# A change to a kernel

A Trainium2 kernel in raw Bass. Each change is traced through the code before it is run; then its result is given, and at the end why.

## The inputs

From the reference program:

~~~python
kernel_name = 'mk_gnn_resnorm_d4_gnn_r8_2c6a7d'
~~~

The reference program's inputs, by name, type and shape:

~~~text
x: float32 [12500, 32]
src: int32 [400000]
dst: int32 [400000]
edge_attr_2: float32 [400000, 2]
edge_attr_3: float32 [400000, 3]
edge_attr_5: float32 [400000, 5]
edge_weight: float32 [400000]
edge_weight1: float32 [400000, 1]
L0_gnn_W: float32 [6, 8, 8]
L1_gnn_weight: float32 [4, 4, 32, 32]
L2_gnn_g: float32 [32, 96]
L2_gnn_mu: float32 [3, 2]
L2_gnn_sigma: float32 [3, 2]
L2_gnn_root: float32 [32, 32]
L2_gnn_bias: float32 [32]
L3_gnn_w1: float32 [1, 64]
L3_gnn_b1: float32 [64]
L3_gnn_w2: float32 [64, 384]
L3_gnn_b2: float32 [384]
~~~

## The kernel

This version passes the check below. Parts that the changes do not touch are left out, as marked.

~~~python
import concourse.bass as bass
from concourse import mybir
from contextlib import ExitStack
import math
F32 = mybir.dt.float32
I32 = mybir.dt.int32
U32 = mybir.dt.uint32
ALU = mybir.AluOpType
ACT = mybir.ActivationFunctionType
AX = mybir.AxisListType
N, E = 12500, 400000
P = 128
TP = E // P
NP, NJ = 125, 100
T = 25
BODY = 5
IT = TP // (T * BODY)
NB, BL = 640, 625
LN_EPS = 1e-5
C3 = 0.5773502588272095
C6 = 0.40824830532073975
QA = 0.3162277638912201
QB = 0.18257418274879456
QC = 0.3651483654975891
PAD = 2000
NT1 = 3250
IT1 = NT1 // (T * BODY)
BF16 = mybir.dt.bfloat16
class Sem:
    def __init__(self, h):
        self.h, self.base, self.inside, self.per = h, 0, 0, {}
class Val:
    def __init__(self, sem, base, const, loop, lag=0):
        self.sem, self.base, self.const, self.loop, self.lag = sem, base, const, loop, lag
    def before(self):
        return Val(self.sem, self.base, self.const, self.loop, self.lag + 1)
    def at(self, loop, i):
        if self.loop is None:
            return self.base + self.const
        per = self.loop.per[self.sem]
        if loop is self.loop:
            return i * per + (self.base + self.const - per * self.lag)
        return self.base + per * (self.loop.n - 1) + self.const
# ... lines 44 to 54 stand in the diff
class Plan:
    def __init__(self):
        self.ops, self.sems, self.loop = [], [], None
    def sem(self, h):
        s = Sem(h)
        self.sems.append(s)
        return s
    def inc(self, s, n):
        if self.loop:
            s.inside += n
            return Val(s, s.base, s.inside, self.loop)
        s.base += n
# ... lines 67 to 73 stand in the diff
    def end(self):
        L, self.loop = self.loop, None
        for s in self.sems:
            if s.inside:
                L.per[s] = s.inside
                s.base += L.n * s.inside
                s.inside = 0
        self.ops.append(L)
    def now_in(self, s):
        return Val(s, s.base, s.inside, self.loop)
    def now(self, s):
        return Val(s, s.base, 0, None)
    def emit(self, name, e):
        def one(o, loop, i):
            eng, fn, waits, sem, n = o
# ... lines 89 to 95 stand in the diff
            if sem and ins is not None:
                ins.then_inc(sem.h, n)
            elif sem:
                e.sem_inc(sem.h, n)
        for o in self.ops:
            if isinstance(o, Loop):
                if any(x[0] == name for x in o.ops):
                    with e.Fori(0, o.n) as i:
                        for x in o.ops:
                            one(x, o, i)
# ... lines 106 to 112 stand in the diff
        def sb(name, shape, dt=F32):
            return ctx.enter_context(nc.sbuf_tensor("s_" + name, shape, dt))
        pl = Plan()
        def sem(name):
            return pl.sem(ctx.enter_context(nc.semaphore("m_" + name)))
        def dram(name, shape, dt=F32):
            return nc.dram_tensor("d_" + name, shape, dt, kind="Internal").ap()
        scan_d = dram("scan", [E, 32])
        T0_d = dram("t0", [N, 128])
        T1_d = dram("t1", [N * 9, 128])
        T2_d = dram("t2", [N, 96])
# ... lines 124 to 129 stand in the diff
        agg = sb("agg", [P, NJ * 32])
        ta = sb("ta", [P, NJ * 32])
        xr = sb("xr", [P, NT1])
        endi = sb("endi", [P, NJ], U32)
        endb = sb("endb", [P, NJ], U32)
        io125 = sb("io125", [P, 125])
        cnt = sb("cnt", [P, NJ])
        rc = sb("rc", [P, NJ])
        mean = sb("mean", [P, NJ])
        var = sb("var", [P, NJ])
        sd = sb("sd", [P, NJ])
        ident = sb("ident", [P, P])
        mfix = sb("mfix", [P, P])
        ones = sb("ones", [P, P])
        fe = sb("fe", [P, 1], U32)
        tails = sb("tails", [P, 32])
        frow = sb("frow", [P, 32])
        cst = sb("cst", [P, 8])
        mug = sb("mug", [P, 6])
        sgg = sb("sgg", [P, 6])
# ... lines 150 to 156 stand in the diff
                self.at = 0
            def __call__(self, n, dt=F32):
                o = self.at
                self.at += n
                assert self.at <= ARENA, self.at
                v = arena[:, o:o + n]
                return v if dt == F32 else v.bitcast(dt)
        psall = ctx.enter_context(nc.psum_tensor("psall", [P, 4096], F32))
        ps = [psall[:, 512 * i:512 * i + 512] for i in range(8)]
        dv, ac, pe, po = sem("dv"), sem("ac"), sem("pe"), sem("po")
# ... lines 167 to 178 stand in the diff
        s_bg = [sem(f"bg{i}") for i in range(3)]
        s_sc = [sem(f"sc{i}") for i in range(2)]
        for eng, s in (("vector", dv), ("scalar", ac), ("tensor", pe), ("gpsimd", po)):
            pl.op(eng, None, sem=s, n=PAD)
        for s in s_row:
            pl.op("sync", None, sem=s, n=16)
        last = {}
        def V(fn, *waits):
            last["v"] = pl.op("vector", fn, [last.get("v"), *waits], dv)
            return last["v"]
        def A(fn, *waits):
            last["a"] = pl.op("scalar", fn, [last.get("a"), *waits], ac)
            return last["a"]
        def M(fn, *waits):
            return pl.op("tensor", fn, waits, pe)
        def G(fn, *waits):
            last["g"] = pl.op("gpsimd", fn, [last.get("g"), *waits], po)
            return last["g"]
        def D(s, fn, *waits, eng="sync"):
            return pl.op(eng, fn, waits, s, 16)
# ... lines 199 to 203 left out
        def barrier():
            vals = [pl.now(s) for s in pl.sems if s.base]
            for eng in ("sync", "scalar", "vector", "tensor", "gpsimd"):
                pl.op(eng, None, vals)
        def bc(ap, dims):
            return ap.to_broadcast(dims)
# ... lines 210 to 214 left out
        cv = Carve()
        dsti = cv(TP, I32)
        dstf = cv(TP)
        q2 = cv(TP)
        v_dst = D(s_ld, lambda e, i: e.dma_start(dsti, dst_v))
        D(s_ix[0], lambda e, i: e.dma_start(xs[0:NP, :], x_v))
# ... lines 221 to 227 stand in the diff
        small(sgg[:, :], SG.rearrange("k d -> (k d)").rearrange("(o c) -> o c", o=1).to_broadcast([P, 6]))
# ... lines 229 to 236 stand in the diff
        G(lambda e, i: e.iota(pidi[:, :], [[0, 1]], base=TP - 1, channel_multiplier=TP))
        G(lambda e, i: e.memset(ones[:, :], 1.0))
        G(lambda e, i: e.memset(ident[:, :], 0.0))
        G(lambda e, i: e.affine_select(out=ident[:, :], in_=ident[:, :], compare_op=ALU.not_equal, fill=1.0,
                                       base=0, pattern=[[-1, P]], channel_multiplier=1))
        tri = sb("tri", [P, P])
        g_c = G(lambda e, i: e.affine_select(out=tri[:, :], in_=ones[:, :], compare_op=ALU.is_gt, fill=0.0,
                                             base=0, pattern=[[1, P]], channel_multiplier=-1))
        V(lambda e, i: e.tensor_copy(dstf, dsti), v_dst)
        memset(mask[:, 0:1], 0.0)
        V(lambda e, i: e.tensor_tensor(mask[:, 1:TP], dstf[:, 1:TP], dstf[:, 0:TP - 1], ALU.is_equal))
        V(lambda e, i: e.tensor_scalar(q2[:, 0:TP], dstf, dstf[:, 0:1], None, ALU.is_equal))
        fef = sb("fef", [P, 1])
        V(lambda e, i: e.tensor_reduce(fef[:, :], q2[:, 0:TP], AX.X, ALU.add))
        pidf = sb("pidf", [P, 1])
# ... lines 252 to 260 stand in the diff
        CEN = [-1.0, -0.333333283662796, 0.3333333730697632, 1.0]
        v = V(lambda e, i: e.tensor_copy(bff[0:1, :], bfi[0:1, :]), l_bf)
        M(lambda e, i: e.matmul(ps[1][0:NP, 0:512], ones[0:1, 0:NP], bff[0:1, 0:512], start=True, stop=True), v)
        m = M(lambda e, i: e.matmul(ps[2][0:NP, 0:128], ones[0:1, 0:NP], bff[0:1, 512:640], start=True, stop=True))
        barrier()
        cv = Carve()
# ... lines 267 to 272 left out
        blk = [cv(BL, I32) for _ in range(6)]
# ... lines 274 to 288 left out
        for j in range(NJ):
            s = j % 3
            sl = j % 6
            got = pl.op("gpsimd", lambda e, i, j=j, sl=sl: e.indirect_dma_start(
# ... lines 293 to 315 left out
        barrier()
        def buckets():
# ... lines 318 to 369 left out
            barrier()
# ... lines 371 to 384 left out
            hv = hb_.rearrange("p (s b) -> p s b", s=5)
# ... lines 386 to 400 left out
            barrier()
# ... lines 402 to 414 left out
            barrier()
# ... lines 416 to 445 left out
            barrier()
# ... lines 447 to 460 left out
            barrier()
        def table(layer):
            cv = Carve()
            if layer == 3:
# ... lines 465 to 473 left out
                barrier()
# ... lines 475 to 504 left out
            S = {0: 512, 1: 4608, 2: 384}[layer]
# ... lines 506 to 510 left out
            for g in range(25):
# ... lines 512 to 523 left out
                if layer == 1:
                    vs = []
                    for q, (b, m) in enumerate(outs):
                        for a3 in range(3):
                            so = st[s][0:NP].rearrange("p (q a b c o) -> p q a b c o", q=4, a=3, b=3, c=2)[:, q, a3]
# ... lines 529 to 561 left out
            barrier()
        def edges(layer):
# ... lines 564 to 569 left out
            AW = {0: 9, 1: 4, 2: 2, 3: 3}[layer]
            np_, tp_ = (NJ, NT1) if layer == 1 else (P, TP)
            msk = xr if layer == 1 else mask
            at = [cv(T * AW) for _ in range(3)]
            si = [cv(32 * (T + 1)) for _ in range(2)]
            so = [cv(32 * (T + 1)) for _ in range(2)]
            mr = [cv(32 * (T + 1)) for _ in range(2)]
            row = [cv(32 * T) for _ in range(2)]
            siv = [a.rearrange("p (f t) -> p f t", f=32) for a in si]
            sov = [a.rearrange("p (f t) -> p f t", f=32) for a in so]
            mrv = [a.rearrange("p (f t) -> p f t", f=32) for a in mr]
            sit = [a[:, :, 1:T + 1].rearrange("p f t -> p t f") for a in siv]
            for a in (0, 1):
# ... lines 583 to 589 stand in the diff
                off[0] += T * n
# ... lines 591 to 607 stand in the diff
                s1x, sn, Q, bm = tmp(5), tmp(3), tmp(9), tmp(1)
            elif layer == 1:
                B, e1, MK, PR, LH, W4, UU = tmp(8), tmp(4), tmp(6), tmp(12), tmp(4), tmp(4), tmp(2)
                OH = [cv(T * NJ) for _ in range(2)]
                MS = [cv(T * 32) for _ in range(2)]
# ... lines 613 to 657 stand in the diff
                def tt(i, k=k):
                    return i * (T * BODY) + k * T
                if layer == 1:
                    vi = va = D(s_at[s], lambda e, i, s=s, tt=tt: e.dma_start(
                        at[s].bitcast(U32), pay_d.rearrange("(p t) c -> p (t c)", p=P)[:, bass.ds(tt(i) * 4, T * 4)]), free(("g", s)))
                else:
                    vi = D(s_ix[s], lambda e, i, s=s, tt=tt: e.dma_start(
                        idx[s].bitcast(I32), src_v[:, bass.ds(tt(i), T)]), free(("g", s)))
                if layer == 0:
                    for o, w_, a_ in ((0, 1, ew1), (1, 3, ea3), (4, 5, ea5)):
                        va = D(s_at[s], lambda e, i, s=s, tt=tt, o=o, w_=w_, a_=a_: e.dma_start(
                            at[s][:, o * T:(o + w_) * T], a_.rearrange("(p t) d -> p (t d)", p=P)[:, bass.ds(tt(i) * w_, T * w_)]),
                            free(("g", s)))
                elif layer == 2:
# ... lines 672 to 682 stand in the diff
                        bass.IndirectOffsetOnAxis(ap=at[s].bitcast(U32)[:, 4 * t:4 * t + 1] if layer == 1 else idx[s][:, t:t + 1], axis=0)),
                        [vi, free(("g", s))] if t == 0 else [], s_g[layer][s], 16)
# ... lines 685 to 696 stand in the diff
                    w7 = work[:, 0:7 * T * 24].rearrange("p (m t c) -> p m t c", m=7, t=T)
                    w4 = work[:, 7 * T * 24:].rearrange("p (t u m) -> p t u m", t=T, u=8)
                    VV(lambda e, i: e.tensor_copy(s1x[:, :, 0:3], a1), va)
                    VV(lambda e, i: e.tensor_copy(s1x[:, :, 3:5], a1[:, :, 0:2]))
                    VV(lambda e, i: e.tensor_scalar(sn, s1x[:, :, 2:5], -1.0, None, ALU.mult))
                    for o0, st_, f in ((2, 4, 0), (1, 2, 1), (5, 2, 3)):
                        VV(lambda e, i, o0=o0, st_=st_, f=f: e.tensor_scalar(
                            Q[:, :, o0:o0 + st_ + 1:st_], a2[:, :, f:f + 1].to_broadcast([P, T, 2]), QA, None, ALU.mult))
                    VV(lambda e, i: e.tensor_scalar(Q[:, :, 4:5], a2[:, :, 2:3], QC, None, ALU.mult))
                    VV(lambda e, i: e.tensor_scalar(bm, a2[:, :, 2:3], -QB, None, ALU.mult))
                    VV(lambda e, i: e.scalar_tensor_tensor(out=Q[:, :, 0:1], in0=a2[:, :, 4:5], scalar=-QA, in1=bm, op0=ALU.mult, op1=ALU.add))
                    VV(lambda e, i: e.scalar_tensor_tensor(out=Q[:, :, 8:9], in0=a2[:, :, 4:5], scalar=QA, in1=bm, op0=ALU.mult, op1=ALU.add))
# ... lines 709 to 726 left out
                elif layer == 1:
# ... lines 728 to 731 left out
                    Mv = MK.rearrange("p t (d k) -> p (t d) k", d=2)
# ... lines 733 to 769 left out
                elif layer == 2:
                    a2 = att.rearrange("p (t d) -> p t d", d=2)
                    DV = DF.rearrange("p t (k d) -> p t k d", k=3)
                    cb = lambda a: a[:, :].unsqueeze(1).to_broadcast([P, T, 6])
                    VV(lambda e, i: e.tensor_tensor(
                        DV, bm2(a2, 3), mug[:, :].rearrange("p (k d) -> p k d", k=3).unsqueeze(1).to_broadcast([P, T, 3, 2]),
                        ALU.subtract), va)
                    VV(lambda e, i: e.tensor_tensor(DF, DF, DF, ALU.mult))
                    VV(lambda e, i: e.tensor_tensor(DF, DF, cb(sgg), ALU.mult))
                    v = VV(lambda e, i: e.tensor_reduce(GS, DV, AX.X, ALU.add))
                    a = AA(lambda e, i: e.activation(GS, GS, ACT.Exp, scale=-0.5), v)
                    wv = work.rearrange("p (q c) -> p q c", c=32)
                    r = VV(lambda e, i: e.tensor_tensor(
                        wv, g0.rearrange("p t (q c) -> p (t q) c", c=32),
                        GS.rearrange("p t (q o) -> p (t q) o", o=1).to_broadcast([P, 3 * T, 32]), ALU.mult), vg, a)
# ... lines 785 to 889 stand in the diff
                    row[s2][0:np_].rearrange("p (t f) -> p t f", t=T), sov[s2][0:np_, :, 1:T + 1].rearrange("p f t -> p t f"), ACT.Copy),
                    vs, prow)
                release(("so", s2), ar_)
                vr = D(s_row[s2], lambda e, i, s2=s2, tt=tt: e.dma_start(
                    scan_d[0:np_ * tp_, :].rearrange("(p t) f -> p (t f)", p=np_)[:, bass.ds(tt(i) * 32, T * 32)], row[s2][0:np_]), ar_, eng="scalar")
                release(("row", s2), vr)
            for k in range(BODY):
                chunk(k)
            pl.end()
            last.clear()
            barrier()
            w = None
            if layer != 1:
# ... lines 903 to 917 left out
            if layer == 2:
                V(lambda e, i: e.tensor_tensor(r3(agg), r3(agg), bj(rc), ALU.mult), w)
                V(lambda e, i: e.tensor_tensor(xs[0:NP, :], agg[0:NP, :], xr[0:NP, 0:NJ * 32], ALU.add))
            else:
                V(lambda e, i: e.tensor_tensor(xs[0:NP, :], xs[0:NP, :], agg[0:NP, :], ALU.add), w)
            V(lambda e, i: e.tensor_reduce(mean[0:NP, :], r3(xs), AX.X, ALU.add))
            V(lambda e, i: e.tensor_scalar(mean[0:NP, :], mean[0:NP, :], 1.0 / 32, None, ALU.mult))
            V(lambda e, i: e.tensor_tensor(r3(xs), r3(xs), bj(mean), ALU.subtract))
            V(lambda e, i: e.tensor_tensor(ta[0:NP, :], xs[0:NP, :], xs[0:NP, :], ALU.mult))
            V(lambda e, i: e.tensor_reduce(var[0:NP, :], r3(ta), AX.X, ALU.add))
            v = V(lambda e, i: e.tensor_scalar(var[0:NP, :], var[0:NP, :], 1.0 / 32, LN_EPS, ALU.mult, ALU.add))
            a = A(lambda e, i: e.activation(sd[0:NP, :], var[0:NP, :], ACT.Sqrt), v)
            V(lambda e, i: e.reciprocal(sd[0:NP, :], sd[0:NP, :]), a)
            v = V(lambda e, i: e.tensor_tensor(r3(xs), r3(xs), bj(sd), ALU.mult))
# ... lines 932 to 938 stand in the diff
            edges(layer)
            if stages == layer:
                break
        blk_ = ctx.enter_context(nc.Block())
        for name in ("sync", "scalar", "vector", "tensor", "gpsimd"):
            def run(e, name=name):
                pl.emit(name, e)
# ... lines 946 to 950 left out
def kernel(**inputs):
# ... lines 952 to 956 left out
    for name in _INS:
        a = _np.ascontiguousarray(inputs[name])
        arrays[f"in_{name}"] = a
        args.append(nc.dram_tensor(f"in_{name}", a.shape, mybir.dt.from_np(a.dtype), kind="ExternalInput").ap())
    args.append(nc.dram_tensor("out_x", (N, 32), F32, kind="ExternalOutput").ap())
# ... lines 962 to 964 left out
~~~

## The check

Each version is built for the chip and then run in the instruction-level simulator with its race detector on. The run must end, and the outputs must be finite and agree with the reference within bounds. A version can fail by a data race, a semaphore race, a deadlock, NaN or inf, wrong values, a read of memory that it has not written, or a refusal by the build. The simulator fills memory that was never written with NaN and refuses most reads of bytes that still belong to an earlier tile. The race detector takes semaphore waits and drains, with what follows from them, as order. Queue order serves between TensorE's matmuls and transposes, except in the row-tile case below; on another engine it does not order a compute instruction's write after an earlier compute instruction's read, whatever the distance. It also counts as data races, when nothing orders them, two engines on one PSUM bank and 32-partition quadrant, reads included; two matmuls from different row tiles of one tiling mode into one bank and quadrant; and two Pool instructions in which different Q7 cores both read or both write the same 16 partitions, the cores being counted from each operand's start partition. A wait on an engine's compute instruction covers its earlier compute instructions. Most reads of SBUF or PSUM bytes last written under another tensor's name are refused, padding included.

## Change 1, to the kernel above

~~~diff
--- before.py
+++ after.py
@@ -44,11 +44,9 @@
 class Late:
     def __init__(self, found, key):
         self.found, self.key = found, key
-    @property
-    def sem(self):
-        return self.found[self.key].sem
-    def at(self, loop, i):
-        return self.found[self.key].before().at(loop, i)
+    def vals(self):
+        got = self.found[self.key]
+        return [v.before() for v in (got if isinstance(got, list) else [got])]
 class Loop:
     def __init__(self, n):
         self.n, self.ops, self.per = n, [], {}
@@ -67,7 +65,14 @@
         return Val(s, s.base, 0, None)
     def op(self, eng, fn, waits=(), sem=None, n=1):
         v = self.inc(sem, n) if sem else None
-        (self.loop.ops if self.loop else self.ops).append((eng, fn, [w for w in waits if w], sem, n))
+        flat, todo = [], list(waits)
+        while todo:
+            w = todo.pop(0)
+            if isinstance(w, (list, tuple)):
+                todo = list(w) + todo
+            elif w:
+                flat.append(w)
+        (self.loop.ops if self.loop else self.ops).append((eng, fn, flat, sem, n))
         return v
     def begin(self, n):
         self.loop = Loop(n)
@@ -89,7 +94,8 @@
             if eng != name:
                 return
             for w in waits:
-                e.wait_ge(w.sem.h, w.at(loop, i))
+                for v in (w.vals() if isinstance(w, Late) else [w]):
+                    e.wait_ge(v.sem.h, v.at(loop, i))
             if name == "gpsimd" and loop is not None and waits:
                 e.sem_inc(self.pool.h, 1)
             ins = fn(e, i) if fn else None
@@ -106,7 +112,7 @@
             else:
                 one(o, None, None)
 def gnn_kernel(nc, x, src, dst, ea2, ea3, ea5, ew, ew1, W0, W1, G2, MU, SG, ROOT, BIAS, w1, b1, w2, b2, out,
-               dbg=None, stages=9):
+               begin=0, stages=9):
     ctx = ExitStack()
     with ctx:
         ctx.enter_context(nc.allow_non_contiguous_dma(reason="small strided loads of weights and block heads"))
@@ -124,6 +130,8 @@
         T3_d = dram("t3", [N, 48])
         pay_d = dram("pay", [P * NT1, 4], U32)
         til_d = dram("til", [NT1])
+        ea3_d = dram("ea3", [P, (TP + T) * 3])
+        ew_d = dram("ew", [P, TP + T])
         cle_d = dram("cle", [N + 1])
         mask = sb("mask", [P, TP])
         xs = sb("x", [P, NJ * 32])
@@ -150,7 +158,7 @@
         biasg = sb("biasg", [P, 32])
         wb = sb("wb", [98, 64])
         w2a = sb("w2a", [65, 384])
-        ARENA = 34200
+        ARENA = 34700
         arena = sb("arena", [P, ARENA])
         class Carve:
             def __init__(self):
@@ -167,12 +175,14 @@
         pl.pool = sem("idle")
         s_ld = sem("ld")
         s_ld2 = sem("ld2")
+        s_cp = sem("cp")
         s_fx = sem("fx")
         s_fi = sem("fi")
         s_st = [sem(f"st{i}") for i in range(2)]
         s_ix = [sem(f"ix{i}") for i in range(3)]
         s_at = [sem(f"at{i}") for i in range(3)]
         s_ng = sem("ng")
+        s_dr = [sem(f"dr{i}") for i in range(3)]
         s_row = [sem(f"row{i}") for i in range(2)]
         s_out = sem("out")
         s_g = [[sem(f"g{l}_{i}") for i in range(3)] for l in range(4)]
@@ -221,7 +231,9 @@
         bfi = cv(NB, I32)
         bff = cv(NB)
         l_bf = D(s_ix[1], lambda e, i: e.dma_start(bfi[0:1, :], dst.rearrange("(a b) -> b a", a=NB)[0:1, :]))
-        n_small = 0
+        for d_, s_, w_ in ((ea3_d, ea3.rearrange("(p t) d -> p (t d)", p=P), 3), (ew_d, ew.rearrange("(p t) -> p t", p=P), 1)):
+            D(s_cp, lambda e, i, d_=d_, s_=s_, w_=w_: e.dma_start(d_[:, 0:TP * w_], s_), eng="scalar")
+            D(s_cp, lambda e, i, d_=d_, s_=s_, w_=w_: e.dma_start(d_[:, TP * w_:(TP + T) * w_], s_[:, 0:T * w_]), eng="scalar")
         def small(dst_ap, src_ap):
             D(s_ix[2], lambda e, i: e.dma_start(dst_ap, src_ap), eng="scalar")
         small(mug[:, :], MU.rearrange("k d -> (k d)").rearrange("(o c) -> o c", o=1).to_broadcast([P, 6]))
@@ -229,8 +241,10 @@
         small(biasg[:, :], BIAS.rearrange("(o c) -> o c", o=1).to_broadcast([P, 32]))
         small(wb[96:97, :], w1)
         small(wb[97:98, :], b1.rearrange("(o c) -> o c", o=1))
-        small(w2a[0:64, :], w2)
-        small(w2a[64:65, :], b2.rearrange("(o c) -> o c", o=1))
+        for r_, q_ in ((w2a[0:64, :], w2), (w2a[64:65, :], b2.rearrange("(o c) -> o c", o=1))):
+            small(r_[:, 0:128], q_[:, 0:128])
+            small(r_[:, 128:384].rearrange("p (u m) -> p u m", u=8)[:, :, 0:24], q_[:, 192:384].rearrange("p (u m) -> p u m", u=8))
+            small(r_[:, 128:384].rearrange("p (u m) -> p u m", u=8)[:, :, 24:32], q_[:, 128:192].rearrange("p (u m) -> p u m", u=8))
         nidi = sb("nidi", [P, NJ], I32)
         g_nid = G(lambda e, i: e.iota(nidi[:, :], [[1, NJ]], base=0, channel_multiplier=NJ))
         pidi = sb("pidi", [P, 1], I32)
@@ -252,9 +266,9 @@
         V(lambda e, i: e.tensor_copy(pidf[:, :], pidi[:, :]), g_c)
         V(lambda e, i: e.tensor_scalar(fef[:, :], fef[:, :], float(-TP), pidf[:, :], ALU.add, ALU.add))
         V(lambda e, i: e.tensor_copy(fe[:, :], fef[:, :]))
-        dg = sb("dg", [P, P])
-        v = V(lambda e, i: e.tensor_scalar(dg[:, :], ident[:, :], dstf[:, 0:1], None, ALU.mult))
-        m = M(lambda e, i: e.matmul(ps[0][:, 0:P], ones[:, :], dg[:, :], start=True, stop=True), v)
+        dg = cv(P)
+        v = V(lambda e, i: e.tensor_scalar(dg, ident[:, :], dstf[:, 0:1], None, ALU.mult))
+        m = M(lambda e, i: e.matmul(ps[0][:, 0:P], ones[:, :], dg, start=True, stop=True), v)
         V(lambda e, i: e.tensor_scalar(mfix[:, :], ps[0][:, 0:P], dstf[:, TP - 1:TP], None, ALU.is_equal), m)
         V(lambda e, i: e.tensor_tensor(mfix[:, :], mfix[:, :], tri[:, :], ALU.mult))
         h3 = 2.0 / 3.0
@@ -583,7 +597,7 @@
                 memset(mrv[a][:, :, 0:1], 0.0)
                 memset(so[a], 0.0)
             work = cv({0: 7 * T * 24 + T * 32, 1: T * 128, 2: T * 96, 3: 0}[layer]) if layer < 3 else None
-            sm = cv({0: 600, 1: 1400, 2: 400, 3: 1200}[layer])
+            sm = ta[:, 0:3200] if layer == 3 else cv({0: 600, 1: 1400, 2: 400}[layer])
             off = [0]
             def tmp(n):
                 o = off[0]
@@ -591,17 +605,15 @@
                 assert off[0] <= sm.shape[1], off
                 return sm[:, o:o + T * n].rearrange("p (t c) -> p t c", t=T)
             if layer == 3:
-                HS = [cv(P * T) for _ in range(2)]
+                HS = [cv(P * T), agg[:, :], xr[:, 0:P * T]]
                 dr = [h[96:98] for h in HS]
                 R5 = [cv(5 * 384) for _ in range(2)]
-                Gm = cv(T * 72)
-                M0 = cv(5 * 8 * 16)
-                M1 = cv(5 * 8 * 8)
-                M2 = cv(3 * 5 * 8 * 24)
-                MO = cv(120)
-                S10 = cv(40)
-                pp = cv(T * 24 * 2)
-                for a in (0, 1):
+                Gm = [cv(T * 96) for _ in range(3)]
+                G0 = [cv(T * 16) for _ in range(3)]
+                YS = [cv(T * 20) for _ in range(3)]
+                M2 = [cv(2 * 5 * 8 * 32) for _ in range(2)]
+                M2c = cv(5 * 8 * 32)
+                for a in range(3):
                     memset(dr[a], 1.0)
                     memset(HS[a][64:65], 1.0)
             if layer == 0:
@@ -613,45 +625,117 @@
             elif layer == 2:
                 DF, GS = tmp(6), tmp(3)
             else:
-                Rn, SQ, n2, yP, ys, yc, Q, F0s, Pv, qm = tmp(3), tmp(3), tmp(1), tmp(3), tmp(5), tmp(3), tmp(9), tmp(8), tmp(8), tmp(4)
+                Rn, SQ, n2, qm = tmp(3), tmp(3), tmp(1), tmp(4)
+                o_ = off[0]
+                M0 = sm[:, o_:o_ + 640]
+                pp = sm[:, o_ + 640:o_ + 1840]
             barrier()
             last.clear()
-            pl.begin(IT1 if layer == 1 else IT)
-            used = {}
-            uses = []
-            class Rel:
-                pass
+            def tv(c, o, w_):
+                return c[:, o * T:(o + w_) * T].rearrange("p (t c) -> p t c", t=T)
+            def b3(a, n):
+                return a.unsqueeze(3).to_broadcast([P, a.shape[1], a.shape[2], n])
+            def bm2(a, n):
+                return a.unsqueeze(2).to_broadcast([P, a.shape[1], n, a.shape[2]])
             rel_now, rel_final = {}, {}
             def free(key):
-                if key in rel_now:
-                    return rel_now[key]
-                box = Later(key)
-                return box
-            class Later:
-                def __init__(self, key):
-                    self.key = key
-                def val(self):
-                    return rel_final[self.key].before()
-                @property
-                def sem(self):
-                    return self.val().sem
-                def at(self, loop, i):
-                    return self.val().at(loop, i)
-            def release(key, v):
-                rel_now[key] = v
-                rel_final[key] = v
+                return rel_now.get(key) or Late(rel_final, key)
+            def release(key, *v):
+                rel_now[key] = rel_final[key] = list(v)
             def VV(fn, *w):
-                last["v"] = pl.op("vector", fn, [last.get("v") or Later("lastv"), *w], dv)
-                rel_final["lastv"] = last["v"]
+                last["v"] = pl.op("vector", fn, [last.get("v") or Late(rel_final, "lastv"), *w], dv)
+                rel_final["lastv"] = [last["v"]]
                 return last["v"]
             def AA(fn, *w):
-                last["a"] = pl.op("scalar", fn, [last.get("a") or Later("lasta"), *w], ac)
-                rel_final["lasta"] = last["a"]
+                last["a"] = pl.op("scalar", fn, [last.get("a") or Late(rel_final, "lasta"), *w], ac)
+                rel_final["lasta"] = [last["a"]]
                 return last["a"]
-            gi = 0
-            hb = 0
+            def GG(fn, *w):
+                last["g"] = pl.op("gpsimd", fn, [last.get("g") or Late(rel_final, "lastg"), *w], po)
+                rel_final["lastg"] = [last["g"]]
+                return last["g"]
+            if layer == 3:
+                Y0 = 0.5 / math.sqrt(math.pi)
+                c1 = math.sqrt(3.0 / (4.0 * math.pi))
+                c2a = 0.5 * math.sqrt(15.0 / math.pi)
+                c2b = 0.25 * math.sqrt(5.0 / math.pi)
+                c2c = 0.25 * math.sqrt(15.0 / math.pi)
+                N0 = math.sqrt(4.0 * math.pi) / math.sqrt(16.0)
+                N1 = math.sqrt(4.0 * math.pi) * math.sqrt(3.0) / math.sqrt(32.0)
+                ahead = {}
+            def ysl(sl):
+                y = YS[sl].rearrange("p (t c) -> p t c", t=T)
+                return y[:, :, 0:3], y[:, :, 3:8], y[:, :, 8:11], y[:, :, 11:20]
+            def slot3(kk):
+                return (kk % BODY) % 3
+            def loads3(kk, first=False):
+                sl = slot3(kk)
+                off_ = (lambda i: 0) if first else (lambda i: i * (T * BODY) + kk * T)
+                w_ = [] if first else [free(("y", sl)), free(("H1", sl))]
+                ahead["at"] = D(s_at[sl], lambda e, i: e.dma_start(
+                    at[sl], ea3_d[:, bass.ds(off_(i) * 3, T * 3)]), *w_)
+                ahead["dr"] = D(s_dr[sl], lambda e, i: e.dma_start(
+                    dr[sl][0:1].rearrange("o (p t) -> o p t", p=P),
+                    ew_d.rearrange("(o p) t -> o p t", o=1)[:, :, bass.ds(off_(i), T)]), *w_)
+            def Y3(kk):
+                sl = slot3(kk)
+                yP, ys, yc, Q = ysl(sl)
+                a3 = at[sl].rearrange("p (t d) -> p t d", d=3)
+                w_ = free(("yfree", sl)) if pl.loop else None
+                VV(lambda e, i: e.tensor_tensor(SQ, a3, a3, ALU.mult), ahead["at"])
+                v = VV(lambda e, i: e.tensor_reduce(n2, SQ, AX.X, ALU.add))
+                a = AA(lambda e, i: e.activation(n2, n2, ACT.Sqrt), v)
+                VV(lambda e, i: e.reciprocal(n2, n2), a)
+                v = VV(lambda e, i: e.tensor_tensor(Rn, a3, n2.to_broadcast([P, T, 3]), ALU.mult), free("ya") if pl.loop else None)
+                first = True
+                for o_, k_ in ((yP, N0 * C3 * c1), (yc, N1 * C3 * c1), (ys, N1 * C6 * c1)):
+                    AA(lambda e, i, o_=o_, k_=k_: e.activation(o_[:, :, 0:2], Rn[:, :, 1:3], ACT.Copy, scale=k_), v, w_)
+                    AA(lambda e, i, o_=o_, k_=k_: e.activation(o_[:, :, 2:3], Rn[:, :, 0:1], ACT.Copy, scale=k_))
+                ya = AA(lambda e, i: e.activation(ys[:, :, 3:5], Rn[:, :, 1:3], ACT.Copy, scale=N1 * C6 * c1))
+                release("ya", ya)
+                X_, Y_, Z_ = (Rn[:, :, c:c + 1].to_broadcast([P, T, 2]) for c in range(3))
+                kq = N1 * QA * c2a
+                for f, g_, o0, st_ in ((X_, Y_, 2, 4), (Y_, Z_, 1, 2), (X_, Z_, 5, 2)):
+                    VV(lambda e, i, f=f, g_=g_, o0=o0, st_=st_: e.scalar_tensor_tensor(
+                        out=Q[:, :, o0:o0 + st_ + 1:st_], in0=f, scalar=kq, in1=g_, op0=ALU.mult, op1=ALU.mult), w_)
+                VV(lambda e, i: e.tensor_tensor(qm[:, :, 0:3], Rn, Rn, ALU.mult))
+                VV(lambda e, i: e.tensor_scalar(qm[:, :, 2:3], qm[:, :, 2:3], 3.0, -1.0, ALU.mult, ALU.add))
+                VV(lambda e, i: e.tensor_scalar(Q[:, :, 4:5], qm[:, :, 2:3], N1 * QC * c2b, None, ALU.mult))
+                VV(lambda e, i: e.tensor_scalar(qm[:, :, 2:3], qm[:, :, 2:3], -N1 * QB * c2b, None, ALU.mult))
+                VV(lambda e, i: e.tensor_tensor(qm[:, :, 3:4], qm[:, :, 0:1], qm[:, :, 1:2], ALU.subtract))
+                kd = N1 * QA * c2c
+                VV(lambda e, i: e.scalar_tensor_tensor(out=Q[:, :, 0:1], in0=qm[:, :, 3:4], scalar=-kd, in1=qm[:, :, 2:3], op0=ALU.mult, op1=ALU.add))
+                v = VV(lambda e, i: e.scalar_tensor_tensor(out=Q[:, :, 8:9], in0=qm[:, :, 3:4], scalar=kd, in1=qm[:, :, 2:3], op0=ALU.mult, op1=ALU.add))
+                release(("y", sl), v, ya)
+            def H3(kk):
+                nonlocal hb
+                sl = slot3(kk)
+                HP = P * T
+                for o in range(0, HP, 512):
+                    w_ = min(512, HP - o)
+                    b = 5 + 2 * (hb % 2)
+                    hb += 1
+                    m = M(lambda e, i, b=b, o=o, w_=w_: e.matmul(
+                        ps[b][0:64, 0:w_], wb[96:98, :], dr[sl][:, o:o + w_], start=True, stop=True),
+                        ahead["dr"], rel_now.get(("hp", b)) or (free(("hp", b)) if pl.loop else None))
+                    a = AA(lambda e, i, b=b, o=o, w_=w_: e.activation(
+                        HS[sl][0:64, o:o + w_], ps[b][0:64, 0:w_], ACT.Relu), m, free(("H", sl)) if pl.loop else None)
+                    release(("hp", b), a)
+                release(("H1", sl), m)
+                release(("h", sl), a)
+            gi = hb = 0
+            if layer == 3:
+                last["v"] = last["a"] = pl.now(dv)
+                loads3(0, True)
+                Y3(0)
+                H3(0)
+                barrier()
+                rel_now.clear()
+                last.clear()
+            pl.begin(IT1 if layer == 1 else IT)
             def chunk(k):
-                nonlocal gi, hb
+                nonlocal gi
+                a = aO = None
                 s, s2 = k % 3, k % 2
                 g0 = gb[s].rearrange("p (t c) -> p t c", t=T)
                 att = at[s]
@@ -672,11 +756,7 @@
                     va = D(s_at[s], lambda e, i, s=s, tt=tt: e.dma_start(
                         at[s], ea2.rearrange("(p t) d -> p (t d)", p=P)[:, bass.ds(tt(i) * 2, T * 2)]), free(("g", s)))
                 elif layer == 3:
-                    va = D(s_at[s], lambda e, i, s=s, tt=tt: e.dma_start(
-                        at[s], ea3.rearrange("(p t) d -> p (t d)", p=P)[:, bass.ds(tt(i) * 3, T * 3)]), free(("g", s)))
-                    vd = D(s_st[s2], lambda e, i, s2=s2, tt=tt: e.dma_start(
-                        dr[s2][0:1].rearrange("o (p t) -> o p t", p=P),
-                        ew.rearrange("(o p t) -> o p t", o=1, p=P)[:, :, bass.ds(tt(i), T)]), free(("dr", s2)))
+                    loads3(k + 1)
                 for t in range(T):
                     vg = pl.op("gpsimd", lambda e, i, s=s, t=t: e.indirect_dma_start(
                         gb[s][:, t * CW:(t + 1) * CW], None, tab,
@@ -685,12 +765,6 @@
                 am = AA(lambda e, i, s2=s2, tt=tt: e.activation(
                     mrv[s2][:, :, 1:T + 1], msk[:, bass.ds(tt(i), T)].unsqueeze(1).to_broadcast([P, 32, T]), ACT.Copy),
                     free(("scan", s2)))
-                def tv(c, o, w_):
-                    return c[:, o * T:(o + w_) * T].rearrange("p (t c) -> p t c", t=T)
-                def b3(a, n):
-                    return a.unsqueeze(3).to_broadcast([P, a.shape[1], a.shape[2], n])
-                def bm2(a, n):
-                    return a.unsqueeze(2).to_broadcast([P, a.shape[1], n, a.shape[2]])
                 S = sit[s2]
                 if layer == 0:
                     a0, a1, a2 = tv(att, 0, 1), tv(att, 1, 3), tv(att, 4, 5)
@@ -785,105 +859,90 @@
                     release(("g", s), r)
                     VV(lambda e, i, S=S: e.tensor_reduce(S, work.rearrange("p (t q c) -> p t c q", t=T, q=3), AX.X, ALU.add))
                 else:
-                    Y0 = 0.5 / math.sqrt(math.pi)
-                    c1 = math.sqrt(3.0 / (4.0 * math.pi))
-                    c2a = 0.5 * math.sqrt(15.0 / math.pi)
-                    c2b = 0.25 * math.sqrt(5.0 / math.pi)
-                    c2c = 0.25 * math.sqrt(15.0 / math.pi)
-                    N0 = math.sqrt(4.0 * math.pi) / math.sqrt(16.0)
-                    N1 = math.sqrt(4.0 * math.pi) * math.sqrt(3.0) / math.sqrt(32.0)
-                    a3 = att.rearrange("p (t d) -> p t d", d=3)
-                    VV(lambda e, i: e.tensor_tensor(SQ, a3, a3, ALU.mult), va)
-                    v = VV(lambda e, i: e.tensor_reduce(n2, SQ, AX.X, ALU.add))
-                    a = AA(lambda e, i: e.activation(n2, n2, ACT.Sqrt), v)
-                    VV(lambda e, i: e.reciprocal(n2, n2), a)
-                    VV(lambda e, i: e.tensor_tensor(Rn, a3, n2.to_broadcast([P, T, 3]), ALU.mult))
-                    for o_, k_, n_ in ((yP, N0 * C3 * c1, 3), (yc, N1 * C3 * c1, 3), (ys, N1 * C6 * c1, 3)):
-                        VV(lambda e, i, o_=o_, k_=k_: e.tensor_scalar(o_[:, :, 0:2], Rn[:, :, 1:3], k_, None, ALU.mult))
-                        VV(lambda e, i, o_=o_, k_=k_: e.tensor_scalar(o_[:, :, 2:3], Rn[:, :, 0:1], k_, None, ALU.mult))
-                    VV(lambda e, i: e.tensor_copy(ys[:, :, 3:5], ys[:, :, 0:2]))
-                    X_, Y_, Z_ = (Rn[:, :, c:c + 1] for c in range(3))
-                    kq = N1 * QA * c2a
-                    for f, g_, h_, o0, st_ in ((X_, Y_, 0, 2, 4), (Y_, Z_, 1, 1, 2), (X_, Z_, 2, 5, 2)):
-                        VV(lambda e, i, f=f, g_=g_: e.scalar_tensor_tensor(out=qm[:, :, 0:1], in0=f, scalar=kq, in1=g_, op0=ALU.mult, op1=ALU.mult))
-                        VV(lambda e, i, o0=o0, st_=st_: e.tensor_copy(Q[:, :, o0:o0 + st_ + 1:st_], qm[:, :, 0:1].to_broadcast([P, T, 2])))
-                    VV(lambda e, i: e.tensor_tensor(qm[:, :, 0:3], Rn, Rn, ALU.mult))
-                    VV(lambda e, i: e.tensor_scalar(qm[:, :, 2:3], qm[:, :, 2:3], 3.0, -1.0, ALU.mult, ALU.add))
-                    VV(lambda e, i: e.tensor_scalar(Q[:, :, 4:5], qm[:, :, 2:3], N1 * QC * c2b, None, ALU.mult))
-                    VV(lambda e, i: e.tensor_scalar(qm[:, :, 2:3], qm[:, :, 2:3], -N1 * QB * c2b, None, ALU.mult))
-                    VV(lambda e, i: e.tensor_tensor(qm[:, :, 3:4], qm[:, :, 0:1], qm[:, :, 1:2], ALU.subtract))
-                    kd = N1 * QA * c2c
-                    VV(lambda e, i: e.scalar_tensor_tensor(out=Q[:, :, 0:1], in0=qm[:, :, 3:4], scalar=-kd, in1=qm[:, :, 2:3], op0=ALU.mult, op1=ALU.add))
-                    VV(lambda e, i: e.scalar_tensor_tensor(out=Q[:, :, 8:9], in0=qm[:, :, 3:4], scalar=kd, in1=qm[:, :, 2:3], op0=ALU.mult, op1=ALU.add))
+                    sl = k % 3
+                    Gv = Gm[sl].rearrange("p (t o m) -> p t o m", t=T, o=3)
+                    Gt = [Gv[:, :, :, 0:24].rearrange("p t o (v k) -> p t v o k", k=3)[:, :, :, :, kk] for kk in range(3)]
+                    yP, ys, yc, yQ = ysl(sl)
+                    G0v = G0[sl].rearrange("p (t c) -> p t c", t=T)
                     FX = g0[:, :, 8:48].rearrange("p t (v c) -> p t v c", c=5)
                     F0 = g0[:, :, 0:8]
                     p1 = pp[:, 0:T * 24].rearrange("p (t v c) -> p t v c", t=T, v=8)
                     p2 = pp[:, T * 24:].rearrange("p (t v c) -> p t v c", t=T, v=8)
-                    Gt = Gm.rearrange("p (t o v k) -> p t v o k", t=T, o=3, v=8)
-                    VV(lambda e, i: e.tensor_scalar(Gt[:, :, :, :, 0], FX[:, :, :, 0:3], N1 * C3 * Y0, None, ALU.mult), vg)
-                    VV(lambda e, i: e.tensor_scalar(F0s, F0, N0 * Y0, None, ALU.mult))
-                    VV(lambda e, i: e.tensor_tensor(p1, FX[:, :, :, 2:5], bm2(ys[:, :, 1:4], 8), ALU.mult))
-                    VV(lambda e, i: e.tensor_tensor(p2, FX[:, :, :, 1:4], bm2(ys[:, :, 2:5], 8), ALU.mult))
-                    VV(lambda e, i: e.tensor_tensor(Gt[:, :, :, :, 1], p1, p2, ALU.subtract))
-                    VV(lambda e, i: e.tensor_tensor(p1, FX[:, :, :, 0:1].to_broadcast([P, T, 8, 3]), bm2(Q[:, :, 0:3], 8), ALU.mult))
-                    VV(lambda e, i: e.tensor_tensor(p2, FX[:, :, :, 1:2].to_broadcast([P, T, 8, 3]), bm2(Q[:, :, 3:6], 8), ALU.mult))
-                    VV(lambda e, i: e.tensor_tensor(p1, p1, p2, ALU.add))
-                    VV(lambda e, i: e.tensor_tensor(p2, FX[:, :, :, 2:3].to_broadcast([P, T, 8, 3]), bm2(Q[:, :, 6:9], 8), ALU.mult))
-                    VV(lambda e, i: e.tensor_tensor(Gt[:, :, :, :, 2], p1, p2, ALU.add))
-                    VV(lambda e, i: e.tensor_tensor(p1, FX[:, :, :, 0:3], bm2(yP, 8), ALU.mult))
-                    VV(lambda e, i: e.tensor_reduce(Pv, p1, AX.X, ALU.add))
-                    HP = P * T
-                    for o in range(0, HP, 512):
-                        w_ = min(512, HP - o)
-                        b = 5 + hb % 2
-                        hb += 1
-                        m = M(lambda e, i, b=b, o=o, w_=w_, s2=s2: e.matmul(
-                            ps[b][0:64, 0:w_], wb[96:98, :], dr[s2][:, o:o + w_], start=True, stop=True),
-                            vd, free(("hp", b)))
-                        a = AA(lambda e, i, b=b, o=o, w_=w_, s2=s2: e.activation(
-                            HS[s2][0:64, o:o + w_], ps[b][0:64, 0:w_], ACT.Relu), m, free(("H", s2)))
-                        release(("hp", b), a)
-                    release(("dr", s2), m)
-                    hv = HS[s2][0:65].rearrange("h (p t) -> h p t", p=P)
+                    yv = rel_now.get(("y", sl)) or Late(rel_final, ("y", sl))
+                    AA(lambda e, i: e.activation(Gt[0], FX[:, :, :, 0:3], ACT.Copy, scale=N1 * C3 * Y0), vg, free(("G", sl)))
+                    ag = AA(lambda e, i: e.activation(G0v[:, :, 0:8], F0, ACT.Copy, scale=N0 * Y0))
+                    GG(lambda e, i: e.tensor_tensor(p1, FX[:, :, :, 2:5], bm2(ys[:, :, 1:4], 8), ALU.mult), vg, yv, free(("G", sl)))
+                    GG(lambda e, i: e.tensor_tensor(p2, FX[:, :, :, 1:4], bm2(ys[:, :, 2:5], 8), ALU.mult))
+                    GG(lambda e, i: e.tensor_tensor(Gt[1], p1, p2, ALU.subtract))
+                    GG(lambda e, i: e.tensor_tensor(p1, FX[:, :, :, 0:1].to_broadcast([P, T, 8, 3]), bm2(yQ[:, :, 0:3], 8), ALU.mult))
+                    GG(lambda e, i: e.tensor_tensor(p2, FX[:, :, :, 1:2].to_broadcast([P, T, 8, 3]), bm2(yQ[:, :, 3:6], 8), ALU.mult))
+                    GG(lambda e, i: e.tensor_tensor(p1, p1, p2, ALU.add))
+                    GG(lambda e, i: e.tensor_tensor(p2, FX[:, :, :, 2:3].to_broadcast([P, T, 8, 3]), bm2(yQ[:, :, 6:9], 8), ALU.mult))
+                    GG(lambda e, i: e.tensor_tensor(Gt[2], p1, p2, ALU.add))
+                    GG(lambda e, i: e.tensor_tensor(Gv[:, :, :, 24:32], bm2(F0, 3), b3(yc, 8), ALU.mult))
+                    GG(lambda e, i: e.tensor_tensor(p1, FX[:, :, :, 0:3], bm2(yP, 8), ALU.mult))
+                    GG(lambda e, i: e.tensor_tensor(p2[:, :, :, 0], p1[:, :, :, 0], p1[:, :, :, 1], ALU.add))
+                    gg = GG(lambda e, i: e.tensor_tensor(G0v[:, :, 8:16], p2[:, :, :, 0], p1[:, :, :, 2], ALU.add))
+                    release(("g", s), gg, ag)
+                    release(("yfree", sl), gg)
+                    hv = HS[sl][0:65].rearrange("h (p t) -> h p t", p=P)
+                    hr = rel_now.get(("h", sl)) or Late(rel_final, ("h", sl))
+                    red = None
+                    M0v = M0.rearrange("p (t u m) -> p t u m", t=5, u=8)
+                    M2cv = M2c.rearrange("p (t u m) -> p t u m", t=5, u=8)
+                    def reduce_on_pe(g5, rs, r):
+                        Mv = M2[rs].rearrange("p (q m) -> p q m", m=32)
+                        for mm in range(32):
+                            m = M(lambda e, i, mm=mm: e.matmul(ps[6][:, 256 * rs:256 * rs + 80], ident[:, :], Mv[:, :, mm],
+                                                               start=mm == 0, stop=mm == 31),
+                                  [r, free(("po", rs))] if mm == 0 else None)
+                        release(("M2", rs), m)
+                        ts_ = slice(g5 * 5, g5 * 5 + 5)
+                        for o2 in range(2):
+                            a_ = AA(lambda e, i, o2=o2: e.activation(
+                                S[:, ts_, 8 + o2:32:3], ps[6][:, 256 * rs + 40 * o2:256 * rs + 40 * o2 + 40]
+                                .rearrange("p (t u) -> p t u", t=5), ACT.Copy), m, free(("scan", s2)))
+                        release(("po", rs), a_)
+                        return a_
                     for g5 in range(5):
                         rs = gi % 2
                         gi += 1
                         for t5 in range(5):
                             t = g5 * 5 + t5
                             m = M(lambda e, i, t=t, t5=t5, hv=hv: e.matmul(
-                                ps[t5][:, 0:384], hv[:, :, t], w2a[:, :], start=True, stop=True), a, free(("rp", t5)))
+                                ps[t5][:, 0:384], hv[:, :, t], w2a[:, :], start=True, stop=True), hr, free(("rp", t5)))
                             ar = AA(lambda e, i, t5=t5, rs=rs: e.activation(
                                 R5[rs][:, t5 * 384:(t5 + 1) * 384], ps[t5][:, 0:384], ACT.Copy), m, free(("R5", rs)))
                             release(("rp", t5), ar)
+                        if g5 == 4:
+                            release(("H", sl), m)
+                        if red:
+                            reduce_on_pe(*red)
                         Rv = R5[rs].rearrange("p (t c) -> p t c", t=5)
                         ts_ = slice(g5 * 5, g5 * 5 + 5)
                         R8 = lambda o, Rv=Rv: Rv[:, :, o:o + 64].rearrange("p t (u v) -> p t u v", u=8)
-                        M0v = M0.rearrange("p (t u m) -> p t u m", t=5, u=8)
-                        M1v = M1.rearrange("p (t u m) -> p t u m", t=5, u=8)
-                        M2v = M2.rearrange("p (o t u m) -> p o t u m", o=3, t=5, u=8)
-                        MOv = MO.rearrange("p (o t u) -> p o t u", o=3, t=5)
-                        S1v = S10.rearrange("p (t u) -> p t u", t=5)
-                        GO = Gm.rearrange("p (t o m) -> p t o m", t=T, o=3)
-                        VV(lambda e, i, R8=R8, ts_=ts_: e.tensor_tensor(M0v[:, :, :, 0:8], R8(0), bm2(F0s[:, ts_], 8), ALU.mult), ar)
-                        VV(lambda e, i, R8=R8, ts_=ts_: e.tensor_tensor(M0v[:, :, :, 8:16], R8(64), bm2(Pv[:, ts_], 8), ALU.mult))
-                        VV(lambda e, i, R8=R8, ts_=ts_, F0=F0: e.tensor_tensor(M1v, R8(128), bm2(F0[:, ts_], 8), ALU.mult))
-                        R11 = Rv[:, :, 192:384].rearrange("p t (u m) -> p t u m", u=8)
-                        for o in range(3):
-                            r = VV(lambda e, i, o=o, ts_=ts_, R11=R11: e.tensor_tensor(M2v[:, o], R11, bm2(GO[:, ts_, o], 8), ALU.mult))
+                        M2v = M2[rs].rearrange("p (o t u m) -> p o t u m", o=2, t=5, u=8)
+                        R11 = Rv[:, :, 128:384].rearrange("p t (u m) -> p t u m", u=8)
+                        for o in range(2):
+                            r = VV(lambda e, i, o=o, ts_=ts_, R11=R11, M2v=M2v: e.tensor_tensor(
+                                M2v[:, o], R11, bm2(Gv[:, ts_, o], 8), ALU.mult), ar, gg, ag, free(("M2", rs)))
+                        red = (g5, rs, r)
+                        VV(lambda e, i, R8=R8, ts_=ts_: e.tensor_tensor(M0v[:, :, :, 0:8], R8(0), bm2(G0v[:, ts_, 0:8], 8), ALU.mult))
+                        VV(lambda e, i, R8=R8, ts_=ts_: e.tensor_tensor(M0v[:, :, :, 8:16], R8(64), bm2(G0v[:, ts_, 8:16], 8), ALU.mult))
+                        r = VV(lambda e, i, ts_=ts_, R11=R11: e.tensor_tensor(M2cv, R11, bm2(Gv[:, ts_, 2], 8), ALU.mult))
                         release(("R5", rs), r)
                         VV(lambda e, i, ts_=ts_, S=S: e.tensor_reduce(S[:, ts_, 0:8], M0v, AX.X, ALU.add))
-                        VV(lambda e, i: e.tensor_reduce(S1v, M1v, AX.X, ALU.add))
-                        VV(lambda e, i: e.tensor_reduce(MO, M2.rearrange("p (q m) -> p q m", m=24), AX.X, ALU.add))
-                        tq = M1[:, 0:120].rearrange("p (t u o) -> p t u o", t=5, u=8)
-                        VV(lambda e, i, ts_=ts_: e.tensor_tensor(tq, S1v.unsqueeze(3).to_broadcast([P, 5, 8, 3]), bm2(yc[:, ts_], 8), ALU.mult))
-                        VV(lambda e, i, ts_=ts_, S=S: e.tensor_tensor(
-                            S[:, ts_, 8:32].rearrange("p t (u o) -> p t u o", o=3), tq, MOv.rearrange("p o t u -> p t u o"), ALU.add))
-                    release(("g", s), last["v"])
-                    release(("H", s2), m)
+                        VV(lambda e, i, ts_=ts_, S=S: e.tensor_reduce(S[:, ts_, 10:32:3], M2cv, AX.X, ALU.add))
+                        if g5 == 1:
+                            Y3(k + 1)
+                        if g5 == 2:
+                            H3(k + 1)
+                    release(("G", sl), last["v"])
+                    aO = reduce_on_pe(*red)
                 prev = sov[(k - 1) % 2] if k else sov[(BODY - 1) % 2]
                 VV(lambda e, i, s2=s2, prev=prev: e.tensor_copy(siv[s2][0:np_, :, 0:1], prev[0:np_, :, T:T + 1]))
                 vs = VV(lambda e, i, s2=s2: e.tensor_tensor_scan(so[s2][0:np_], mr[s2][0:np_], si[s2][0:np_], 0.0, ALU.mult, ALU.add),
-                        am, free(("so", s2)), a if layer == 1 else None)
+                        am, free(("so", s2)), {1: a, 3: aO}.get(layer))
                 release(("scan", s2), vs)
                 prow = D_prev = free(("row", s2))
                 ar_ = AA(lambda e, i, s2=s2: e.activation(
@@ -932,7 +991,7 @@
             if layer == 3 or stages == layer:
                 D(s_out, lambda e, i: e.dma_start(out.rearrange("(p j) f -> p (j f)", p=NP), xs[0:NP, :]), v)
             barrier()
-        for layer in range(4):
+        for layer in range(begin, 4):
             if layer == 1:
                 buckets()
             table(layer)
~~~

### Trace

1. Hunks in order.
- `Late.vals`, `Plan.op`, `emit`: waits may be lists, which are flattened.
- Signature: `begin=0` replaces `dbg`.
- New DRAM `ea3_d` [128, 9450] and `ew_d` [128, 3150].
- `ARENA` 34200 to 34700.
- New semaphores `s_cp`, `s_dr[0..2]`.
- Four DRAM copies on `s_cp`; `n_small` removed.
- `w2a` columns 128:384 loaded as 8 groups of 24+8.
- `dg` moves into the arena.
- Layer 3 `sm` becomes `ta`.
- `HS` = arena, `agg`, `xr`; triple `Gm`, `G0`, `YS`; double `M2`; `M2c`; `M0` and `pp` inside `sm`.
- New `free`, `release`, `GG`, `loads3`, `Y3`, `H3` (banks 5, 7) and a prologue.
- `chunk` calls `loads3(k + 1)`.
- `tv`, `b3`, `bm2` hoisted.
- Layer 3 body: Pool products, `reduce_on_pe` into `ps[6]`, scan waits on `aO`.
- Layer loop starts at `begin`.

2. Wait plumbing. `release` stores lists and `op` flattens them, dropping `None`. `Late.vals` also accepts a single `Val`. Does a lagged wait go negative on trip 0? `pe` gains 25+160+7 = 192 per chunk, 960 per body, below `PAD` = 2000. Any other use of `n_small` would lie in lines left out.

3. Arena, layer 3, in words: `at` 225, `si/so/mr` 4992, `row` 1600, `HS[0]` 3200, `R5` 3840, `Gm` 7200, `G0` 1200, `YS` 1500, `M2` 5120, `M2c` 1280, together 30157. The carving of `gb` and `idx` is left out; 4543 words remain for it. In `sm`, `tmp` takes 11×25 = 275, `M0` is 275:915 and `pp` is 915:2115, inside 3200.

4. SBUF bytes per partition. `mask` 12500, `xs`, `agg`, `ta` 38400, `xr` 13000, `arena` 138800: 202700. `endi`, `endb` 800, `io125` 500, five [P, NJ] tiles 2000, `ident`, `mfix`, `ones`, `tri` 2048: 208048. The remaining printed tiles add 2672, giving 210720. The Trainium skill, "SBUF — State Buffer", gives about 208 KiB (212992 bytes) usable after the descriptor scratch. About 2.2 KiB is spare; allocations in left-out lines cannot be counted. Net growth is 2000 − 512 = 1488 bytes.

5. Setup. The `s_cp` copies write disjoint column ranges, and the first `barrier()` waits on the full 64 on every engine. The last `loads3(5)`, at i = 24, has offset 24×125+125 = 3125 and reads columns 3125:3150 of `ew_d`, the padded copy. `dg` is written by `V` and read by `M(..., v)`, and `barrier()` precedes the next `Carve()`. The `w2a` pieces cover 128 + 8×(24+8) = 384 columns.

6. Writers before first reads. `memset(dr[a], 1.0)` and `memset(HS[a][64:65], 1.0)` run for all three slots before the barrier. `H3` fills rows 0:64 in 6×512+128 = 3200 columns, so `hv` rows 0:65 are written. `Gm` columns 0:24 come from `Gt[0..2]` and 24:32 from the `Gv[:, :, :, 24:32]` line. `G0v` gets 0:8 from `ag` and 8:16 from `gg`. `S` gets 0:8 and 10:32:3 from DVE, 8:32:3 and 9:32:3 from ACT, which is all 32 columns with no overlap. The Pool operands are all SBUF, start at partition 0 and have three free dims.

7. Slot rotation. Chunks 0..4 consume slots 0,1,2,0,1 and prefetch slots 1,2,0,1,0.
- Chunk 0 takes `yv` and `hr` as `Late` on slot 0: `Y3(5)` and `H3(5)` of the previous trip, and on trip 0 the prologue with its barrier.
- `loads3(5)` in chunk 4 waits on `("y", 0)` and `("H1", 0)` from chunk 2, the last readers of `at[0]` and `dr[0]`.
- `Y3(5)` waits on `("yfree", 0)`, chunk 3's `gg`; `H3(5)` waits on `("H", 0)` from chunk 3.
- `Rn` is rewritten behind `free("ya")`.
Each `s_at` and `s_dr` slot has one DMA in flight, since the next one waits on consumers of the last. Every wait points at an instruction emitted earlier or in the previous trip, so no cycle forms.

8. Banks 5 and 7. `b = 5 + 2 * (hb % 2)`; each matmul waits on `("hp", b)`, the ACT read of that same bank. The body makes 35 uses, so both ends use bank 7, and the `Late` key still names the last reader of bank 7. Banks 0..4 keep `free(("rp", t5))`.

9. Bank 6. `reduce_on_pe` writes `ps[6][:, 256 * rs:256 * rs + 80]`: columns 0:80 for rs = 0 and 256:336 for rs = 1. Both lie in one 512-column bank, on all four quadrants. The first matmul waits only on `[r, free(("po", rs))]`. Is the PE write for rs = 1 ordered after the ACT read for rs = 0? Trip 0, chunk 0, with `gi` starting at 0:
- g5 = 0, rs = 0: five matmuls, five `ar`, DVE `r0`.
- g5 = 1, rs = 1: five matmuls and five `ar` (call the last ar1). Then `reduce_on_pe(0, 0, r0)` emits 32 matmuls and two ACT copies C0 reading `ps[6]` columns 0:80. C0 follows ar1 in the ACT chain. `r1` waits on `ar1, gg, ag, free(("M2", 1))`.
- g5 = 2: five matmuls wait on `hr` and `("rp", t5)`, the g5 = 1 copies, ending at ar1. Then `reduce_on_pe(1, 1, r1)` writes `ps[6]` columns 256:336.

10. What that write follows. `r1` reaches ACT only up to ar1, `ag` is earlier still, and `gg` descends from earlier work. `("po", 1)` is a `Late` on the previous trip. PE queue order adds the g5 = 2 matmuls, which reach ar1 and no further. `Y3(1)` puts ACT instructions after C0, but it is emitted after `r1` and no PE instruction waits on it at this point. `H3(1)`, whose matmuls wait on ACT, comes at the end of g5 = 2, after this reduction. In the other direction, C0 waits on `m` of the rs = 0 reduction and on `("scan", s2)`, neither of which follows the rs = 1 write. So nothing orders C0 against these 32 matmuls. The Trainium skill, "PSUM — Partial Sum Buffer", states that two engines on one bank and quadrant collide even at different addresses, and that guards go by bank and quadrant. The check counts this pair as a data race.

11. Middle and last groups. The reduction of group 2 follows the `H3` matmuls, which wait on ACT reads later than C1, so that pair is ordered. Group 3's reduction reaches only the g5 = 3 `ar` copies, which precede C2, and the closing `aO = reduce_on_pe(*red)` reaches only the g5 = 4 copies, which precede C3. Both repeat the conflict, on every chunk through i = 24.

12. Rest. The `start=True` of one half clears the bank's bits after the other group has finished accumulating, and the data stays, so the sums hold. `M2[rs]` is rewritten behind `free(("M2", rs))`, and the scan waits on `aO`, which follows all ACT writes to `S`. The reuse of `agg` after the loop lies in lines left out.

13. Weighing. A refusal for space would come first, but the printed allocations fit with about 2.2 KiB spare. Layers 0 to 2 change only in wait plumbing. The missing order on bank 6 does not depend on the schedule and is met in layer 3, trip 0, chunk 0, at g5 = 2. The version is expected to fail there with a PSUM bank conflict between the TensorE write and the ScalarE read.

Verdict before the run: it fails with a data race (chance of passing: 4 in 100).

### Result

The version failed with a data race.

~~~text
PsumBankConflict: PSUM bank conflict (core 0): Activation READ(psall) and the earlier PE WRITE(psall) both use PSUM bank 6, partitions 0-31, and nothing orders them: the earlier instruction is PE instruction #7444 and engine Activation is only synchronized with PE instructions through #7435.
Prior Instruction I-17899 :  PE Matmult out=[dt.float32@psall_set+3328:[[4096, 128], [1, 80]]] in=[dt.float32@s_arena_set+29995:[[34700, 128], [32, 80]], dt.float32@s_ident_set:[[128, 128], [1, 128]]] start_tensor_calc=False stop_tensor_calc=False tile_size=(128, 128) tile_position=(0, 0)  update:S[m_pe]++1
Current Instruction I-5631 : ACT Activation wait:S[m_dv]>=R[Activation_tmp_5512] out=[dt.float32@s_arena_set+4109:[[34700, 128], [1, 5], [78, 8]]] in=[dt.float32@psall_set+3072:[[4096, 128], [1, 40]], 0, 1, 0] func=ActivationFunctionType.Copy  update:S[m_ac]++1
~~~

## Trying a fix

Steps 9 to 11 found this fault. ACT's READ at 3072 is C0, ps[6] columns 0:80; PE's WRITE at 3328 (#7444, beyond #7435) is the rs = 1 half. A repair must make each reduction wait for the bank's latest ACT copy; banks 0 to 5 and 7 are taken.

~~~diff
--- before.py
+++ after.py
@@ -896,5 +896,5 @@
                             m = M(lambda e, i, mm=mm: e.matmul(ps[6][:, 256 * rs:256 * rs + 80], ident[:, :], Mv[:, :, mm],
                                                                start=mm == 0, stop=mm == 31),
-                                  [r, free(("po", rs))] if mm == 0 else None)
+                                  [r, free("po")] if mm == 0 else None)
                         release(("M2", rs), m)
                         ts_ = slice(g5 * 5, g5 * 5 + 5)
@@ -903,5 +903,5 @@
                                 S[:, ts_, 8 + o2:32:3], ps[6][:, 256 * rs + 40 * o2:256 * rs + 40 * o2 + 40]
                                 .rearrange("p (t u) -> p t u", t=5), ACT.Copy), m, free(("scan", s2)))
-                        release(("po", rs), a_)
+                        release("po", a_)
                         return a_
                     for g5 in range(5):
~~~

With one key for bank 6, the first matmul of every reduction waits for both copies of the reduction before it; chunk 0 takes the last one of the previous trip. Those copies are emitted earlier and wait on nothing later, so no cycle forms. ACT gains 270 per trip, below PAD, and no space is added. The other handoffs, in banks 5 and 7, `M2` and `Gm`, read as ordered. A fault in left-out lines or a hidden numeric slip remains the risk. Chance of passing: 88 in 100.

The patched version passed the check.

The run confirms that a wait for the bank's latest copies suffices in the check; the patched version was not run on a chip. The patch cures the fault and gives up the overlap of one half's matmuls with the other half's copies. The try's "columns 0:80" is the range of both copies in C0: the reported read is the first of them and takes 40 columns, 0:40. The try's "must" is too strong, since the banks can be shared out differently: another repair, untested, is `H3` on bank 5 alone, with the halves in banks 6 and 7.

## Why change 1 failed

The deciding rule, given in the message and in the Trainium skill, "PSUM — Partial Sum Buffer", is that two engines are kept apart by bank and quadrant, not by address. Before the change, bank 6 was one of the two `hb` banks, each guarded as a whole by `("hp", b)`, and the reductions ran on VectorE from SBUF.

A chip is harmed: by the same page, accesses by two engines that overlap in time on one bank and quadrant raise `PSUM_COLLISION` even at disjoint columns, and colliding reads mostly return wrong data.

The trace in hindsight. Steps 9 and 10 decided it.

Step 6 has one false detail: the Pool operands "have three free dims". The last two `GG` lines use `p2[:, :, :, 0]` and `G0v[:, :, 8:16]`, which have two.

Steps 2, 3, 4 and 12 rested on left-out lines. The failing run reached layer 3, so the build had accepted the kernel, which settles `n_small` and both space doubts. The repeats in step 11 are the same fault; the failing run stopped before showing them separately, and the single key `"po"` orders them too. The reuse of `agg` after the loop was first run in the patched version, which passed.

To carry over. When a change double-buffers a matmul output inside PSUM, compute the bank of each half (column offset over 512 fp32). If both halves share a bank and quadrant, a wait keyed per half does not by itself order the write to one half against the other engine's read of the other half. Some other chain of waits must do so, as the `H3` matmuls do for group 2 in step 11, or the key must cover the whole bank.
